# State-space long convolution, then a quantized gated feed-forward with residual

A Trainium2 kernel in raw Bass, and a series of changes to it. Each change is traced through the code, then its result is given.

The kernel builds a convolution kernel per head, stores it in `k_back`, and reads it back as Toeplitz blocks with which the tensor engine convolves sixteen tiles of 128 rows. Each convolved tile is masked by length, quantized, turned into `q_t`, multiplied by rounded gate and up weights, passed through a squared ReLU, quantized again into `inter_q`, turned into `i_t`, and multiplied by the down weights before the residual is added. Sync, scalar and GpSimd queues issue the loads and stores, the tensor engine runs transposes and matmuls into PSUM banks, and the scalar and vector engines evacuate and scale them. The sync, tensor, scalar and vector engines each run their own copy of `body` through `iterations`, with two tiles peeled at each end of a runtime loop. Counting semaphores, raised by the producing instruction and compared with counts that mostly follow the tile number, order the shared buffers and banks.

## The inputs

The reference program's inputs, by name, type and shape:

~~~text
x: float32 [64, 32, 512]
itok_B_8_3872: int32 [64]
L0_cond_log_dt: float32 [32]
L0_cond_C: float32 [32, 64, 2]
L0_cond_log_A_real: float32 [32, 64]
L0_cond_A_imag: float32 [32, 64]
L0_cond_D: float32 [32]
L0_ffn_w_gate: float32 [1376, 512]
L0_ffn_w_up: float32 [1376, 512]
L0_ffn_w_down: float32 [512, 1376]
L0_ffn_s_gate: float32 [1]
L0_ffn_s_up: float32 [1]
L0_ffn_s_down: float32 [1]
~~~

## The kernel

This version passes the check below. Parts that the changes do not touch are left out, as marked.

~~~python
from contextlib import ExitStack
import concourse.bass as bass
from concourse import mybir
P = 128
ALU = mybir.AluOpType
ACT = mybir.ActivationFunctionType
AX = mybir.AxisListType
BF16 = mybir.dt.bfloat16
F32 = mybir.dt.float32
I32 = mybir.dt.int32
I16 = mybir.dt.int16
ROUND = 1.5 * 2.0 ** 23
EPS = 1e-5
SQRT7 = 7.0 ** 0.5
LOG2E = 1.4426950408889634
LN2_HI, LN2_LO = 0.693145751953125, 1.42860677e-06
TWO_PI = (6.28125, 0.0019352436065673828, 6.3618434e-08)
HALF_PI = 1.5707963267948966
def adaln_ffn(nc, x, length, log_dt, C, log_A_real, A_imag, Dskip,
              w_gate, w_up, w_down, s_gate, s_up, s_down, out):
    B, H, L = x.shape
    N = log_A_real.shape[1]
    I = w_gate.shape[0]
    assert B * 2 == P and L == 4 * P and N * 2 == P and w_gate.shape[1] == L
    T = B * H // P
    KB = L // P
    IB = -(-I // P)
    IR = I - (IB - 1) * P
    HG = H // 2
    JB = 32
    JA = L // JB
    CH = [(0, 416), (416, 512), (928, I - 928)]
    NC = len(CH)
    IG = -(-IB // 2)
    SPLIT = 6
    IT_SPLIT = 6
    k_back = nc.dram_tensor("k_back", [H, L + P], F32, kind="Internal")
    with ExitStack() as ctx:
        def sb(name, shape, dt=F32):
            return ctx.enter_context(nc.sbuf_tensor(name, shape, dt))
        def psum(name):
            return ctx.enter_context(nc.psum_tensor(name, [P, 512], F32))
        def sem(name):
            return ctx.enter_context(nc.semaphore(name))
# ... lines 45 to 51 left out
        DOWN_ACT, DOWN_DVE = (0, 2, 4), (1, 3, 5)
        COPY_ACT, COPY_DVE = (5, 7, 9, 11), (0, 1, 2, 3, 4, 6, 8, 10)
        def down_bank(g):
            return conv_ps if g in DOWN_DVE else down_ps
# ... lines 56 to 116 left out
        gu_scale = [sb(f"gu_scale{p}", [P, 2]) for p in range(2)]
        q_t = [sb(f"q_t{p}", [P, KB, P], BF16) for p in range(2)]
        g2 = [sb(f"g2_{p}", [P, 512]) for p in range(2)]
        inter = sb("inter", [P, I])
        imax = sb("imax", [P, NC])
        gamma = sb("gamma", [P, 1])
        gam127 = sb("gam127", [P, 1])
        iscale = sb("iscale", [P, 1])
        oscale = [sb(f"oscale{p}", [P, 1]) for p in range(2)]
        inter_q = sb("inter_q", [P, I], I16)
        i_t = sb("i_t", [P, IB, P], BF16)
        o_sb = [sb(f"o_sb{p}", [P, L]) for p in range(2)]
        y_low = y_r[:].bitcast(BF16)[:, ::2]
        pt = [inter[:, i * HG * JB // 2:(i + 1) * HG * JB // 2] for i in range(4)]
        steps_i = o_sb[0][:].bitcast(I32)
        par_loaded = sem("par_loaded")
        d_loaded = sem("d_loaded")
        dve_summed = sem("dve_summed")
        rest_loaded = sem("rest_loaded")
        w_loaded = [[sem(f"w_loaded{m}{i}") for i in range(2)] for m in range(3)]
        x_loaded = [sem(f"x_loaded{p}") for p in range(2)]
        res_loaded = [sem(f"res_loaded{p}") for p in range(2)]
        toep_loaded = [sem(f"toep_loaded{p}") for p in range(2)]
        stored = [sem(f"stored{p}") for p in range(2)]
        k_zeroed = sem("k_zeroed")
        k_stored = [sem(f"k_stored{i}") for i in range(3)]
        pool_step = sem("pool_step")
# ... lines 144 to 175 left out
        gu_done = sem("gu_done")
        relu_done = sem("relu_done")
        g2_ready = sem("g2_ready")
        inter_ready = sem("inter_ready")
        inter_quant = sem("inter_quant")
        last_quant = sem("last_quant")
        it_turned = sem("it_turned")
        it_act_copied = sem("it_act_copied")
        it_dve_copied = sem("it_dve_copied")
        down_done = sem("down_done")
        out_ready = sem("out_ready")
        def wait(eng, s, v):
            if not isinstance(v, int) or v > 0:
                eng.wait_ge(s, v)
        def weight_part(m, i):
            first, n = (SPLIT * P, I) if m == 2 else (SPLIT, IB)
            cut = slice(0, first) if i == 0 else slice(first, n)
            return (slice(None), slice(None), cut) if m == 2 else (slice(None), cut, slice(None))
        def in_dram(t, tile, half):
            return t[:, bass.ds(2 * tile + half, 1), :].rearrange("b h s -> b (h s)")
        def half_rows(half):
            return slice(half * B, (half + 1) * B)
        LOOP0, LOOP1 = 2, T - 2
        def iterations(eng, body, last=T):
            for m in range(LOOP0):
                body(m, m // 2, m % 2, m)
            with eng.Fori(LOOP0 // 2, LOOP1 // 2) as i:
                for p in range(2):
                    body(2 * i + p, i, p, None)
            for m in range(LOOP1, last + 1):
                body(m, m // 2, m % 2, m)
        def inner_blocks(k):
            m, g = k // IG, k % IG
            c0, c1 = 2 * g * P, min((2 * g + 2) * P, I)
            bank = wt_ps[k % 4][:].bitcast(I16).rearrange("p (k c) -> p k c", k=KB)
            return (gate_t, up_t)[m][:, :, c0:c1], bank[:, :, 0:c1 - c0]
        def down_blocks(g):
            c, bank = 2 * g, down_bank(g)[:].bitcast(I16)
            if c < IB - 1:
                return down_t[:, c:c + 2, :], bank.rearrange("p (c o) -> p c o", c=2)
            return down_t[0:IR, c, :], bank[0:IR, 0:L]
        PAR_LOADS, REST_LOADS = 5, 5
        K_EARLY = 4
        K_PARTS = [(0, 0, K_EARLY), (0, K_EARLY, HG), (1, 0, HG)]
        block = ctx.enter_context(nc.Block())
        @block.sync
        def _(sp):
# ... lines 223 to 226 left out
            ):
                sp.dma_start(dst, src).then_inc(par_loaded, 16)
            def load_x(tile, p):
                for half in range(2):
                    sp.dma_start(x_in[p][half_rows(half), :], in_dram(x, tile, half)).then_inc(x_loaded[p], 16)
            def load_inner(m, w):
                full = w[0:(IB - 1) * P, :].rearrange("(c p) k -> p c k", p=P)
                sp.dma_start(raw[m][:, 0:SPLIT, :], full[:, 0:SPLIT, :]).then_inc(w_loaded[m][0], 16)
                sp.dma_start(raw[m][:, SPLIT:IB - 1, :], full[:, SPLIT:, :]).then_inc(w_loaded[m][1], 16)
                sp.dma_start(raw[m][0:IR, IB - 1, :], w[(IB - 1) * P:I, :]).then_inc(w_loaded[m][1], 16)
            load_inner(0, w_gate)
            load_x(0, 0)
# ... lines 239 to 241 left out
            for i in range(2):
                s = weight_part(2, i)
                sp.dma_start(raw[2][s], down_rows[s]).then_inc(w_loaded[2][i], 16)
            sp.wait_ge(zeros_ready, 1)
            for g in range(2):
                heads = k_back.ap()[g * HG:(g + 1) * HG]
                sp.dma_start(heads[:, L:L + P], zeros[:]).then_inc(k_zeroed, 16)
            def load_toep(tile, p):
                src = bass.AP(k_back, (2 * tile) * (L + P), [[1, P], [L + P, 2], [1, L]])
                sp.dma_start(toep[p][:], src).then_inc(toep_loaded[p], 16)
            def store_k(i):
                g, h0, h1 = K_PARTS[i]
                sp.wait_ge(k_ready, i + 1)
                dst = k_back.ap()[g * HG + h0:g * HG + h1, 0:L].rearrange("h (a b) -> a h b", b=JB)
                sp.dma_start(dst, k_sb[32 * i:32 * i + JA, h0:h1, :]).then_inc(k_stored[i], 16)
            store_k(0)
            sp.wait_ge(k_zeroed, 32)
            sp.wait_ge(k_stored[0], 16)
            load_toep(0, 0)
            load_toep(1, 1)
            store_k(1)
            store_k(2)
            sp.wait_ge(k_stored[1], 16)
            sp.wait_ge(k_stored[2], 16)
            def body(m, j, p, k):
                n = m + 2
                if k is None or k < T - 2:
                    sp.wait_ge(xt_turned, n - 1)
                    load_x(n, p)
                    sp.wait_ge(conv_done, n - 1)
                    load_toep(n, p)
                if k is None or k >= 2:
                    sp.wait_ge(out_ready, m - 1)
                    for half in range(2):
                        sp.dma_start(in_dram(out, m - 2, half), o_sb[p][half_rows(half), :]).then_inc(stored[p], 16)
                if k is None or k < T:
                    for half in range(2):
                        sp.dma_start(x_res[p][half_rows(half), :], in_dram(x, m, half)).then_inc(res_loaded[p], 16)
            iterations(sp, body, T + 1)
            for p in range(2):
                sp.wait_ge(stored[p], 32 * (T // 2))
        @block.gpsimd
        def _(pool):
# ... lines 285 to 298 left out
            def step(ins):
                ins.then_inc(pool_step, 1)
                steps_done[0] += 1
                pool.wait_ge(pool_step, steps_done[0])
            def both(a):
                return a.broadcast_to([P, 2, HG])
# ... lines 305 to 321 left out
        def _(pe):
# ... lines 323 to 327 left out
            mm.then_inc(par_turned, 1)
            def mean(m):
                if m < 2:
                    pe.wait_ge(w_summed, 2 * (m + 1))
                else:
                    pe.wait_ge(w_summed, 5)
                    pe.wait_ge(dve_summed, 1)
                wait(pe, winv_ready, m)
                for i in range(2):
                    mm = pe.matmul(down_ps[:, m:m + 1], averaging[:], wsum[:, m, i:i + 1],
                                   start=(i == 0), stop=(i == 1))
                mm.then_inc(w_mean_ps, 1)
            def xt(n, j, p):
                pe.wait_ge(x_loaded[p], 32 * (j + 1))
                wait(pe, xt_copied, n)
                wait(pe, it_act_copied, n - 2)
                for i in range(KB):
                    mm = pe.transpose(tr_act_ps[:, i * P:(i + 1) * P], x_in[p][:, i * P:(i + 1) * P], ident[:])
                mm.then_inc(xt_turned, 1)
            def conv(n, j, p):
                pe.wait_ge(xt_copied, n + 1)
                pe.wait_ge(toep_loaded[p], 16 * (j + 1))
                wait(pe, y_masked, n)
                for i in range(KB):
                    for half in range(2):
                        mm = pe.matmul(conv_ps[half * B:(half + 1) * B, 0:L - i * P],
                                       x_t[:, i, half * B:(half + 1) * B], toep[p][:, half, i * P:L],
                                       start=(i == 0), stop=(i == KB - 1))
                mm.then_inc(conv_done, 1)
            def qt(n):
                pe.wait_ge(y_rounded, n + 1)
                wait(pe, q_copied, n)
                wait(pe, it_dve_copied, n - 1)
                for i in range(KB):
                    mm = pe.transpose(tr_dve_ps[:, i * P // 2:(i + 1) * P // 2].bitcast(BF16),
                                      y_low[:, i * P:(i + 1) * P], ident_bf[:])
                mm.then_inc(q_turned, 1)
            def copied(k):
                if k in COPY_ACT:
                    pe.wait_ge(w_act_copied, COPY_ACT.index(k) + 1)
                else:
                    pe.wait_ge(w_dve_copied, COPY_DVE.index(k) + 1)
            def turn_inner(m, g0, groups):
                for g in groups:
                    k = g0 + g
                    pe.wait_ge(w_rounded[m][0 if 2 * g + 2 <= SPLIT else 1], 1)
                    if k >= 4:
                        copied(k - 4)
                    bank = wt_ps[k % 4][:].bitcast(BF16).rearrange("p (k c) -> p k c", k=KB)
                    for c in range(2 * g, min(2 * g + 2, IB)):
                        r = P if c < IB - 1 else IR
                        o = (c - 2 * g) * P
                        for i in range(KB):
                            mm = pe.transpose(bank[:, i, o:o + r], w_bits[m][0:r, c, i * P:(i + 1) * P],
                                              ident_bf[0:r, 0:r])
                    mm.then_inc(w_turned, 1)
            def turn_down(g):
                pe.wait_ge(w_rounded[2][0 if 2 * g + 2 <= SPLIT else 1], 1)
                if g in DOWN_DVE:
                    pe.wait_ge(y_masked, 3)
                    wait(pe, down_dve_copied, DOWN_DVE.index(g))
                else:
                    wait(pe, down_act_copied, DOWN_ACT.index(g))
                bank = down_bank(g)[:].bitcast(BF16).rearrange("p (c o) -> p c o", c=2)
                for c in range(2 * g, min(2 * g + 2, IB)):
                    r = P if c < IB - 1 else IR
                    for i in range(KB):
                        mm = pe.transpose(bank[0:r, c - 2 * g, i * P:(i + 1) * P],
                                          w_bits[2][:, i, c * P:c * P + r], ident_bf[:])
                mm.then_inc(down_turned, 1)
            def keep_clock(n):
                for _ in range(n):
                    pe.matmul(conv_ps[:], ident_bf[:], steps[:, 0:L // 2].bitcast(BF16), start=True, stop=True)
            mean(0)
            pe.wait_ge(ident_ready, 1)
            pe.wait_ge(par_copied, 1)
            turn_inner(0, 0, range(3))
            xt(0, 0, 0)
            keep_clock(4)
            pe.wait_ge(tables_ready, 1)
            def k_head(i, h):
                g = K_PARTS[i][0]
                dst = tr_dve_ps[32 * i:32 * i + JA, h * JB:(h + 1) * JB]
                return pe.matmul(dst, ka[g][:, h], kb[g][:, h], start=True, stop=True)
            for h in range(K_EARLY):
                mm = k_head(0, h)
            mm.then_inc(k_summed, 1)
            mean(1)
            pe.wait_ge(tables_ready, 2)
            for h in range(HG):
                k_head(2, h)
                if h >= K_EARLY:
                    mm = k_head(1, h)
            mm.then_inc(k_summed, 1)
            keep_clock(4)
            turn_inner(0, 0, range(3, IG))
            turn_inner(1, IG, range(0, 3))
# ... lines 425 to 431 left out
            def products(m, p, c, k):
                c0, cn = CH[c]
                bank = (NC * p + c) % 2
                pe.wait_ge(q_copied, m + 1)
                if k == 0:
                    pe.wait_ge(w_dve_copied, len(COPY_DVE))
                    pe.wait_ge(w_act_copied, len(COPY_ACT) if c else COPY_ACT.index(IG + 1) + 1)
                wait(pe, relu_done, NC * m + c - 1)
                wait(pe, inter_ready, NC * m + c - 1)
                for i in range(KB):
                    pe.matmul(gate_ps[bank][:, 0:cn], q_t[p][:, i, :], gate_t[:, i, c0:c0 + cn],
                              start=(i == 0), stop=(i == KB - 1))
                    mm = pe.matmul(up_ps[bank][:, 0:cn], q_t[p][:, i, :], up_t[:, i, c0:c0 + cn],
                                   start=(i == 0), stop=(i == KB - 1))
                mm.then_inc(gu_done, 1)
            def turn_inter(m, k):
                if k == T:
                    pe.wait_ge(y_masked, T)
                    keep_clock(8)
                    pe.wait_ge(last_quant, 1)
                else:
                    pe.wait_ge(inter_quant, m)
                pe.wait_ge(xt_copied, m + 2 if k is None else min(k + 2, T))
                for c in range(IT_SPLIT):
                    mm = pe.transpose(tr_act_ps[:, c * P // 2:(c + 1) * P // 2].bitcast(BF16),
                                      inter_q[:, c * P:(c + 1) * P].bitcast(BF16), ident_bf[:])
                mm.then_inc(it_turned, 1)
                if k == T:
                    pe.wait_ge(inter_quant, m)
                pe.wait_ge(q_copied, m + 1 if k is None else min(k + 1, T))
                for c in range(IT_SPLIT, IB):
                    r = P if c < IB - 1 else IR
                    o = (c - IT_SPLIT) * P // 2
                    mm = pe.transpose(tr_dve_ps[0:r, o:o + P // 2].bitcast(BF16),
                                      inter_q[:, c * P:c * P + r].bitcast(BF16), ident_bf[:])
                mm.then_inc(it_turned, 1)
            def down(m, k):
                pe.wait_ge(it_act_copied, m)
                if k == 1:
                    pe.wait_ge(down_act_copied, len(DOWN_ACT))
                    pe.wait_ge(down_dve_copied, len(DOWN_DVE))
                wait(pe, out_ready, m - 1)
                for c in range(IB):
                    if c == IT_SPLIT:
                        pe.wait_ge(it_dve_copied, m)
                    r = P if c < IB - 1 else IR
                    mm = pe.matmul(down_ps[:], i_t[0:r, c, :], down_t[0:r, c, :],
                                   start=(c == 0), stop=(c == IB - 1))
                mm.then_inc(down_done, 1)
            def body(m, j, p, k):
                if k is None or k < T:
                    products(m, p, 0, k)
                if k is None or k >= 1:
                    turn_inter(m, k)
                if k == 1:
                    turn_down(0)
                if k is None or k < T:
                    products(m, p, 1, k)
                    if k == 0:
                        mean(2)
                    if k == 1:
                        turn_down(1)
                    products(m, p, 2, k)
                    if k == 1:
                        turn_down(2)
                if k is None or k < T - 2:
                    xt(m + 2, j + 1, p)
                if k == 1:
                    turn_down(3)
                    qt(m + 1)
                    turn_down(4)
                    turn_down(5)
                if k is None or k >= 1:
                    down(m, k)
                if k is None or (k < T - 1 and k != 1):
                    qt(m + 1)
                if k is None or k < T - 2:
                    conv(m + 2, j + 1, p)
            iterations(pe, body)
        @block.scalar
        def _(act):
            def weight_sum(m, i):
                act.wait_ge(w_loaded[m][i], 16 if m == 2 or i == 0 else 32)
                nc.scalar.activation(w_bits[m][weight_part(m, i)], raw[m][weight_part(m, i)], ACT.Abs,
                                     accum_out=wsum[:, m, i:i + 1]).then_inc(w_summed, 1)
            def weight_round(m, i):
                act.wait_ge(winv_ready, m + 1)
                cut = weight_part(m, i)
                nc.scalar.activation(w_int[m][cut], raw[m][cut], ACT.Copy,
                                     scale=winv[:, m:m + 1]).then_inc(w_rounded[m][i], 1)
            def weight_copy(k):
                act.wait_ge(w_turned, k + 1)
                dst, src = inner_blocks(k)
                nc.scalar.activation(dst, src, ACT.Sign).then_inc(w_act_copied, 1)
            def down_copy(g):
                act.wait_ge(down_turned, g + 1)
                dst, src = down_blocks(g)
                nc.scalar.activation(dst, src, ACT.Sign).then_inc(down_act_copied, 1)
            def xt_copy(n):
                act.wait_ge(xt_turned, n + 1)
                nc.scalar.copy(x_t[:].rearrange("p k t -> p (k t)"), tr_act_ps[:]).then_inc(xt_copied, 1)
            def y_sum(n, p):
                act.wait_ge(y_masked, n + 1)
                wait(act, q_turned, n)
                nc.scalar.activation(y_r[:], y[:], ACT.Abs, accum_out=ysum[p][:]).then_inc(y_summed, 1)
            def y_round(n):
                act.wait_ge(yscale_ready, n + 1)
                nc.scalar.activation(y_r[:], y[:], ACT.Identity, bias=round_col[:],
                                     scale=yscale[:]).then_inc(y_rounded, 1)
            for g in range(2):
                act.dma_start(ldt_in[:, g:g + 1],
                              log_dt[g * HG:(g + 1) * HG].rearrange("(h a) -> h a", a=1)).then_inc(par_loaded, 16)
            act.wait_ge(zeros_ready, 2)
            for i in range(3):
                g, h0, h1 = K_PARTS[i]
                last = 32 * i + JA - 1
                act.dma_start(d_tail[last:last + 1, h0:h1, JB - 1],
                              Dskip[g * HG + h0:g * HG + h1].rearrange("(a h) -> a h", a=1),
                              allow_slow_non_contiguous=True).then_inc(d_loaded, 16)
            act.wait_ge(dve_consts, 1)
            nc.scalar.activation(warm[:], round_col[:], ACT.Abs)
            weight_sum(0, 0)
# ... lines 554 to 567 left out
            def body(m, j, p, k):
                def relu_square(c):
                    cn = CH[c][1]
                    bank = (NC * p + c) % 2
                    act.wait_ge(gu_done, NC * m + c + 1)
                    wait(act, inter_ready, NC * m + c - 1)
                    nc.scalar.activation(g2[bank][:, 0:cn], gate_ps[bank][:, 0:cn], ACT.Relu,
                                         scale=gu_scale[p][:, 0:1]).then_inc(relu_done, 1)
                    act.wait_ge(relu_done, NC * m + c + 1)
                    nc.scalar.activation(g2[bank][:, 0:cn], g2[bank][:, 0:cn],
                                         ACT.Square).then_inc(g2_ready, 1)
                if k is None or k < T:
                    act.wait_ge(yscale_ready, m + 1)
                    relu_square(0)
                if k is None or k < T - 1:
                    y_sum(m + 1, 1 - p)
                if k == 1:
                    down_copy(0)
                if k is None or k >= 1:
                    act.wait_ge(it_turned, 2 * m - 1)
                    nc.scalar.copy(i_t[:, 0:IT_SPLIT, :].rearrange("p c t -> p (c t)"),
                                   tr_act_ps[:, 0:IT_SPLIT * P // 2].bitcast(I16)).then_inc(it_act_copied, 1)
                if k is None or k < T:
                    relu_square(1)
                if k is None or k < T - 1:
                    y_round(m + 1)
                if k is None or k < T:
                    relu_square(2)
                if k == 1:
                    down_copy(2)
                if k is None or k < T - 2:
                    xt_copy(m + 2)
                if k == 0:
                    weight_round(2, 0)
                if k == 1:
                    down_copy(4)
            iterations(act, body)
        @block.vector
        def _(dve):
            v = nc.vector
            count = [0]
            def mark(ins):
                ins.then_inc(dve_step, 1)
                count[0] += 1
                return count[0]
            def after(n):
                dve.wait_ge(dve_step, n)
            def step(ins):
                after(mark(ins))
            v.memset(f[:, :, :, 0], 0.0)
            v.memset(round_col[:], ROUND)
            for m in range(2):
                v.memset(raw[m][IR:P, IB - 1, :], 0.0)
            v.memset(averaging[:], 1.0 / (I * L)).then_inc(dve_consts, 1)
            v.memset(zeros[:], 0.0).then_inc(zeros_ready, 1)
            v.memset(d_tail[:], 0.0).then_inc(zeros_ready, 1)
            dve.wait_ge(pool_consts, 3)
            v.tensor_copy(steps[:], steps_i)
            v.tensor_copy(ident_bf[:], ident[:]).then_inc(ident_ready, 1)
            dve.wait_ge(par_loaded, 16 * PAR_LOADS)
            v.tensor_copy(par_in[:, 2], c_in[:, :, :, 0])
            v.tensor_copy(par_in[:, 3], c_in[:, :, :, 1])
            v.tensor_copy(par_in[:, 4], ldt_in[:].rearrange("h (g a) -> h g a", a=1).broadcast_to([HG, 2, N])
                          ).then_inc(par_packed, 1)
            dve.wait_ge(par_turned, 1)
            v.tensor_copy(par[:].rearrange("p i h -> p (i h)"), tr_act_ps[:, 0:5 * HG]).then_inc(par_copied, 1)
            dve.wait_ge(par_copied, 1)
            FACT = [1.0]
            for d in range(1, 8):
# ... lines 637 to 757 left out
            def weight_mean(m, step):
                dve.wait_ge(w_mean_ps, m + 1)
                v.tensor_copy(wscale[:, m:m + 1], down_ps[:, m:m + 1])
                step(v.tensor_scalar(weps[:, m:m + 1], down_ps[:, m:m + 1], EPS, None, ALU.add))
                v.reciprocal(winv[:, m:m + 1], weps[:, m:m + 1]).then_inc(winv_ready, 1)
# ... lines 763 to 785 left out
            def weight_copy(k):
                dve.wait_ge(w_turned, k + 1)
                dst, src = inner_blocks(k)
                v.tensor_scalar(dst, src, -1.0, 1.0, ALU.max, ALU.min).then_inc(w_dve_copied, 1)
            def weight_round(m, i):
                cut = weight_part(m, i)
                v.tensor_scalar(w_int[m][cut], raw[m][cut], winv[:, m:m + 1], None,
                                ALU.mult).then_inc(w_rounded[m][i], 1)
            def down_copy(g):
                dve.wait_ge(down_turned, g + 1)
                dst, src = down_blocks(g)
                v.tensor_scalar(dst, src, -1.0, 1.0, ALU.max, ALU.min).then_inc(down_dve_copied, 1)
            def y_mask(n):
                dve.wait_ge(conv_done, n + 1)
                v.scalar_tensor_tensor(out=y[:], in0=steps[:], scalar=lens[:], in1=conv_ps[:, ::-1],
                                       op0=ALU.is_lt, op1=ALU.mult).then_inc(y_masked, 1)
            def y_scale(n, p, step):
                dve.wait_ge(y_summed, n + 1)
                v.tensor_scalar(beta[p][:], ysum[p][:], 1.0 / L, None, ALU.mult)
                step(v.tensor_scalar(ybe[:], ysum[p][:], 1.0 / L, EPS, ALU.mult, ALU.add))
                step(v.reciprocal(yinv[:], ybe[:]))
                v.tensor_scalar(gu_scale[p][:], wscale[:, 0:2], beta[p][:], None, ALU.mult)
                v.tensor_scalar(yscale[:], yinv[:], SQRT7, None, ALU.mult).then_inc(yscale_ready, 1)
            def q_copy(n, p):
                dve.wait_ge(q_turned, n + 1)
                v.tensor_scalar(q_t[p][:].rearrange("p k t -> p (k t)"), tr_dve_ps[:, 0:L // 2].bitcast(I16),
                                -8.0, 7.0, ALU.max, ALU.min).then_inc(q_copied, 1)
            def k_copy(i):
                g, h0, h1 = K_PARTS[i]
                dve.wait_ge(k_summed, min(i, 1) + 1)
                rows_i = slice(32 * i, 32 * i + JA)
                bank = tr_dve_ps[rows_i, :].rearrange("a (h b) -> a h b", b=JB)
                v.tensor_tensor(k_sb[rows_i, h0:h1, :], bank[:, h0:h1, ::-1], d_tail[rows_i, h0:h1, :],
                                ALU.add).then_inc(k_ready, 1)
            weight_copy(0)
            dve.wait_ge(d_loaded, 48)
            k_copy(0)
            dve.wait_ge(winv_ready, 1)
            weight_round(0, 1)
            weight_mean(1, step)
            weight_copy(1)
            weight_copy(2)
            dve.wait_ge(rest_loaded, 16 * REST_LOADS)
            v.tensor_copy(lens[:], len_i[:])
            step(v.tensor_tensor(wscale[:, 0:2], wscale[:, 0:2], scl[:, 0:2], ALU.mult))
# ... lines 831 to 840 left out
            y_mask(1)
            dve.wait_ge(w_loaded[2][1], 16)
            v.tensor_reduce(wsum[:, 2, 1:2], raw[2][weight_part(2, 1)], AX.XY, ALU.add,
                            apply_absolute_value=True).then_inc(dve_summed, 1)
            STEPS = 6
            BEFORE = [count[0]]
            def body(m, j, p, k):
                done = [0]
                def step(ins):
                    ins.then_inc(dve_step, 1)
                    done[0] += 1
                    dve.wait_ge(dve_step, BEFORE[0] + done[0] if k is not None
                                else BEFORE[0] + STEPS * (m - LOOP0) + done[0])
                def gated(c):
                    c0, cn = CH[c]
                    bank = (NC * p + c) % 2
                    dve.wait_ge(g2_ready, NC * m + c + 1)
                    v.scalar_tensor_tensor(out=inter[:, c0:c0 + cn], in0=up_ps[bank][:, 0:cn],
                                           scalar=gu_scale[p][:, 1:2], in1=g2[bank][:, 0:cn],
                                           op0=ALU.mult, op1=ALU.mult).then_inc(inter_ready, 1)
                    dve.wait_ge(inter_ready, NC * m + c + 1)
                    return v.tensor_reduce(imax[:, c:c + 1], inter[:, c0:c0 + cn], AX.X, ALU.max,
                                           apply_absolute_value=True)
                if k is None or 1 <= k < T:
                    dve.wait_ge(inter_quant, m)
                if k is None or k < T:
                    gated(0)
                if k is None or k < T - 1:
                    y_scale(m + 1, 1 - p, step)
                if k == 0:
                    weight_mean(2, step)
                    dve.wait_ge(winv_ready, 3)
                    v.scalar_tensor_tensor(out=wscale_dn[:], in0=wscale[:, 2:3], scalar=1.0 / 127.0,
                                           in1=scl[:, 2:3], op0=ALU.mult, op1=ALU.mult)
                if k is None or k >= 1:
                    dve.wait_ge(it_turned, 2 * m)
                    nb = IB - 1 - IT_SPLIT
                    v.tensor_copy(i_t[:, IT_SPLIT:IB - 1, :].rearrange("p c t -> p (c t)"),
                                  tr_dve_ps[:, 0:nb * P // 2].bitcast(I16))
                    v.tensor_copy(i_t[0:IR, IB - 1, :], tr_dve_ps[0:IR, nb * P // 2:(nb + 1) * P // 2].bitcast(I16)
                                  ).then_inc(it_dve_copied, 1)
                if k is None or k < T:
                    gated(1)
                if k == 0:
                    weight_round(2, 1)
# ... lines 886 to 890 left out
                    step(gated(2))
                if k is None or k < T - 1:
                    q_copy(m + 1, 1 - p)
                if k is None or k < T:
                    step(v.tensor_reduce(gamma[:], imax[:], AX.X, ALU.max))
                    v.tensor_scalar(oscale[p][:], gamma[:], wscale_dn[:], None, ALU.mult)
                    step(v.tensor_scalar(gam127[:], gamma[:], EPS, 1.0 / 127.0, ALU.add, ALU.mult))
                    step(v.reciprocal(iscale[:], gam127[:]))
                    if k != T - 1:
                        v.tensor_scalar(inter_q[:], inter[:], iscale[:], None, ALU.mult).then_inc(inter_quant, 1)
                    else:
                        for cut, ready in ((slice(0, IT_SPLIT * P), last_quant), (slice(IT_SPLIT * P, I), inter_quant)):
                            v.tensor_scalar(inter_q[:, cut], inter[:, cut], iscale[:], None,
                                            ALU.mult).then_inc(ready, 1)
                if k == 1:
                    down_copy(5)
                if k is None or k >= 1:
                    dve.wait_ge(down_done, m)
                    before = (m - 1) // 2 if k is not None else (j - 1 + p)
                    dve.wait_ge(res_loaded[1 - p], 32 * (before + 1))
                    if k is None or before > 0:
                        dve.wait_ge(stored[1 - p], 32 * before)
                    v.scalar_tensor_tensor(out=o_sb[1 - p][:], in0=down_ps[:], scalar=oscale[1 - p][:],
                                           in1=x_res[1 - p][:], op0=ALU.mult, op1=ALU.add).then_inc(out_ready, 1)
# ... lines 915 to 923 left out
_INS = ['x', 'itok_B_8_3872', 'L0_cond_log_dt', 'L0_cond_C', 'L0_cond_log_A_real', 'L0_cond_A_imag', 'L0_cond_D',
        'L0_ffn_w_gate', 'L0_ffn_w_up', 'L0_ffn_w_down', 'L0_ffn_s_gate', 'L0_ffn_s_up', 'L0_ffn_s_down']
_OUTS = [((64, 32, 512), 'float32')]
def kernel(**inputs):
# ... lines 928 to 933 left out
    for name in _INS:
        a = _np.ascontiguousarray(inputs[name])
        arrays[f"in_{name}_dram"] = a
        args.append(nc.dram_tensor(f"in_{name}_dram", a.shape, _mybir.dt.from_np(a.dtype), kind="ExternalInput").ap())
    for i, (shape, dtype) in enumerate(_OUTS):
        dt = _mybir.dt.from_np(_np.dtype(dtype))
        args.append(nc.dram_tensor(f"out_{i}_dram", shape, dt, kind="ExternalOutput").ap())
# ... lines 941 to 944 left out
~~~

## The check

Each version is built for the chip and then run in the instruction-level simulator with its race detector on. The run must end, and the outputs must be finite and agree with the reference within bounds. A version can fail by a data race (a PSUM bank conflict among them), a semaphore race, a deadlock, NaN or inf, wrong values, a read of memory that it has not written, or a refusal by the build. The simulator fills memory that was never written with NaN and refuses most reads of bytes that still belong to an earlier tile.

## Change 1, to the kernel above

This one passes the check and is taken as given; a later change starts from it.

~~~diff
--- before.py
+++ after.py
@@ -182,6 +182,7 @@
         it_turned = sem("it_turned")
         it_act_copied = sem("it_act_copied")
         it_dve_copied = sem("it_dve_copied")
+        it_loaded = sem("it_loaded")
         down_done = sem("down_done")
         out_ready = sem("out_ready")
         def wait(eng, s, v):
@@ -197,12 +198,7 @@
             return slice(half * B, (half + 1) * B)
         LOOP0, LOOP1 = 2, T - 2
         def iterations(eng, body, last=T):
-            for m in range(LOOP0):
-                body(m, m // 2, m % 2, m)
-            with eng.Fori(LOOP0 // 2, LOOP1 // 2) as i:
-                for p in range(2):
-                    body(2 * i + p, i, p, None)
-            for m in range(LOOP1, last + 1):
+            for m in range(last + 1):
                 body(m, m // 2, m % 2, m)
         def inner_blocks(k):
             m, g = k // IG, k % IG
~~~

## Change 2, to the kernel above

~~~diff
--- before.py
+++ after.py
@@ -371,8 +371,7 @@
                 for g in groups:
                     k = g0 + g
                     pe.wait_ge(w_rounded[m][0 if 2 * g + 2 <= SPLIT else 1], 1)
-                    if k >= 4:
-                        copied(k - 4)
+                    wait(pe, w_act_copied if k % 2 else w_dve_copied, (k - 4) // 2 + 1)
                     bank = wt_ps[k % 4][:].bitcast(BF16).rearrange("p (k c) -> p k c", k=KB)
                     for c in range(2 * g, min(2 * g + 2, IB)):
                         r = P if c < IB - 1 else IR
@@ -384,7 +383,7 @@
             def turn_down(g):
                 pe.wait_ge(w_rounded[2][0 if 2 * g + 2 <= SPLIT else 1], 1)
                 if g in DOWN_DVE:
-                    pe.wait_ge(y_masked, 3)
+                    pe.wait_ge(y_masked, 2)
                     wait(pe, down_dve_copied, DOWN_DVE.index(g))
                 else:
                     wait(pe, down_act_copied, DOWN_ACT.index(g))
@@ -402,8 +401,8 @@
             pe.wait_ge(ident_ready, 1)
             pe.wait_ge(par_copied, 1)
             turn_inner(0, 0, range(3))
+            mean(1)
             xt(0, 0, 0)
-            keep_clock(4)
             pe.wait_ge(tables_ready, 1)
             def k_head(i, h):
                 g = K_PARTS[i][0]
@@ -412,7 +411,6 @@
             for h in range(K_EARLY):
                 mm = k_head(0, h)
             mm.then_inc(k_summed, 1)
-            mean(1)
             pe.wait_ge(tables_ready, 2)
             for h in range(HG):
                 k_head(2, h)
~~~

The change picks the semaphore in `turn_inner` by the parity of `k`, lowers the `y_masked` wait in `turn_down` to 2, moves `mean(1)` earlier and drops one `keep_clock(4)`. Two things are to be checked: whether each new `turn_inner` wait covers copy `k - 4` without depending on later transposes, and whether `y_masked` at 2 means `conv_ps` has no unread result when `turn_down` writes it.

`COPY_ACT` is `(5, 7, 9, 11)`, and the scalar `weight_copy` first runs `act.wait_ge(w_turned, k + 1)`, so the earliest scalar copy needs `w_turned` at 6. `turn_inner` raises `w_turned` once per `k`. For `k` from 0 to 3 the new count is at most 0 and `wait` emits nothing. For `k` of 4 it asks `w_dve_copied` for 1, which is copy 0.

In `turn_inner(0, 0, range(3, IG))`, `k` of 5 asks `w_act_copied` for (5 - 4) // 2 + 1 = 1, although copy 1 is in `COPY_DVE`. `w_turned` then stands at 5. The tensor engine waits for a scalar copy, copy 5 waits for the sixth increment, and that increment follows the transposes behind the tensor engine's own wait. The vector engine's copy 6 needs 7. The circle is closed.

The `y_masked` wait is weakened as well. `conv(2)` already waits for 2, so by itself the new wait no longer keeps `turn_down(1)` from overwriting `conv_ps` before `y_mask(2)` reads it. It lies in the `k == 1` body, which the tensor engine never reaches.

Verdict: it deadlocks.

Result: the version deadlocked.

~~~text
DeadlockException: Deadlock detected!
simulate(): machine quiescent with 35 timeline(s) still parked — deadlock:
  core 0 I-1075: parked on SemWait { wait: SyncWait { sync_type: semaphore, id: 145, ant_name: Some("w_turned"), wait_mode: sem_ge_imm, wait_value: Some(6), wait_reg: None }, receive_overhead_ns: 8 }
  core 0 I-1077: parked on DeviceAcquire { device: Engine { engine: Activation, component: WAIT_STAGE }, role: OTHER, parts: DeviceParts { mask: 65535, mode: 0 } }
  core 0 I-1079: parked on DeviceAcquire { device: Engine { engine: Activation, component: WAIT_STAGE }, role: OTHER, parts: DeviceParts { mask: 65535, mode: 0 } }
  core 0 I-1081: parked on DeviceAcquire { device: Engine { engine: Activation, component: WAIT_STAGE }, role: OTHER, parts: DeviceParts { mask: 65535, mode: 0 } }
[cut]
~~~

## Change 3, on top of change 1

~~~diff
--- before.py
+++ after.py
@@ -123,7 +123,8 @@
         gam127 = sb("gam127", [P, 1])
         iscale = sb("iscale", [P, 1])
         oscale = [sb(f"oscale{p}", [P, 1]) for p in range(2)]
-        inter_q = sb("inter_q", [P, I], I16)
+        inter_q = sb("inter_q", [P, IB * P], I16)
+        it_int = sb("it_int", [P, IB, P], I16)
         i_t = sb("i_t", [P, IB, P], BF16)
         o_sb = [sb(f"o_sb{p}", [P, L]) for p in range(2)]
         y_low = y_r[:].bitcast(BF16)[:, ::2]
@@ -261,6 +262,10 @@
             sp.wait_ge(k_stored[2], 16)
             def body(m, j, p, k):
                 n = m + 2
+                if 1 <= k < T:
+                    sp.wait_ge(inter_quant, m)
+                    wait(sp, it_dve_copied, m - 1)
+                    sp.dma_start_transpose(it_int[:], inter_q[:]).then_inc(it_loaded, 16)
                 if k is None or k < T - 2:
                     sp.wait_ge(xt_turned, n - 1)
                     load_x(n, p)
@@ -336,7 +341,6 @@
             def xt(n, j, p):
                 pe.wait_ge(x_loaded[p], 32 * (j + 1))
                 wait(pe, xt_copied, n)
-                wait(pe, it_act_copied, n - 2)
                 for i in range(KB):
                     mm = pe.transpose(tr_act_ps[:, i * P:(i + 1) * P], x_in[p][:, i * P:(i + 1) * P], ident[:])
                 mm.then_inc(xt_turned, 1)
@@ -440,21 +444,17 @@
                     mm = pe.matmul(up_ps[bank][:, 0:cn], q_t[p][:, i, :], up_t[:, i, c0:c0 + cn],
                                    start=(i == 0), stop=(i == KB - 1))
                 mm.then_inc(gu_done, 1)
-            def turn_inter(m, k):
-                if k == T:
-                    pe.wait_ge(y_masked, T)
-                    keep_clock(8)
-                    pe.wait_ge(last_quant, 1)
-                else:
-                    pe.wait_ge(inter_quant, m)
-                pe.wait_ge(xt_copied, m + 2 if k is None else min(k + 2, T))
+            def turn_last():
+                pe.wait_ge(y_masked, T)
+                keep_clock(8)
+                pe.wait_ge(last_quant, 1)
+                pe.wait_ge(xt_copied, T)
                 for c in range(IT_SPLIT):
                     mm = pe.transpose(tr_act_ps[:, c * P // 2:(c + 1) * P // 2].bitcast(BF16),
                                       inter_q[:, c * P:(c + 1) * P].bitcast(BF16), ident_bf[:])
                 mm.then_inc(it_turned, 1)
-                if k == T:
-                    pe.wait_ge(inter_quant, m)
-                pe.wait_ge(q_copied, m + 1 if k is None else min(k + 1, T))
+                pe.wait_ge(inter_quant, T)
+                pe.wait_ge(q_copied, T)
                 for c in range(IT_SPLIT, IB):
                     r = P if c < IB - 1 else IR
                     o = (c - IT_SPLIT) * P // 2
@@ -462,13 +462,16 @@
                                       inter_q[:, c * P:c * P + r].bitcast(BF16), ident_bf[:])
                 mm.then_inc(it_turned, 1)
             def down(m, k):
-                pe.wait_ge(it_act_copied, m)
+                if k == T:
+                    pe.wait_ge(it_act_copied, 1)
+                else:
+                    pe.wait_ge(it_dve_copied, m)
                 if k == 1:
                     pe.wait_ge(down_act_copied, len(DOWN_ACT))
                     pe.wait_ge(down_dve_copied, len(DOWN_DVE))
                 wait(pe, out_ready, m - 1)
                 for c in range(IB):
-                    if c == IT_SPLIT:
+                    if c == IT_SPLIT and k == T:
                         pe.wait_ge(it_dve_copied, m)
                     r = P if c < IB - 1 else IR
                     mm = pe.matmul(down_ps[:], i_t[0:r, c, :], down_t[0:r, c, :],
@@ -477,8 +480,8 @@
             def body(m, j, p, k):
                 if k is None or k < T:
                     products(m, p, 0, k)
-                if k is None or k >= 1:
-                    turn_inter(m, k)
+                if k == T:
+                    turn_last()
                 if k == 1:
                     turn_down(0)
                 if k is None or k < T:
@@ -579,8 +582,9 @@
                     y_sum(m + 1, 1 - p)
                 if k == 1:
                     down_copy(0)
-                if k is None or k >= 1:
-                    act.wait_ge(it_turned, 2 * m - 1)
+                if k == T:
+                    act.wait_ge(it_turned, 1)
+                    act.wait_ge(down_done, T - 1)
                     nc.scalar.copy(i_t[:, 0:IT_SPLIT, :].rearrange("p c t -> p (c t)"),
                                    tr_act_ps[:, 0:IT_SPLIT * P // 2].bitcast(I16)).then_inc(it_act_copied, 1)
                 if k is None or k < T:
@@ -612,6 +616,7 @@
                 after(mark(ins))
             v.memset(f[:, :, :, 0], 0.0)
             v.memset(round_col[:], ROUND)
+            v.memset(inter_q[:, I:IB * P], 0)
             for m in range(2):
                 v.memset(raw[m][IR:P, IB - 1, :], 0.0)
             v.memset(averaging[:], 1.0 / (I * L)).then_inc(dve_consts, 1)
@@ -868,8 +873,13 @@
                     dve.wait_ge(winv_ready, 3)
                     v.scalar_tensor_tensor(out=wscale_dn[:], in0=wscale[:, 2:3], scalar=1.0 / 127.0,
                                            in1=scl[:, 2:3], op0=ALU.mult, op1=ALU.mult)
-                if k is None or k >= 1:
-                    dve.wait_ge(it_turned, 2 * m)
+                if 1 <= k < T:
+                    dve.wait_ge(it_loaded, 16 * m)
+                    wait(dve, down_done, m - 1)
+                    v.tensor_copy(i_t[:], it_int[:]).then_inc(it_dve_copied, 1)
+                if k == T:
+                    dve.wait_ge(it_turned, 2)
+                    dve.wait_ge(down_done, T - 1)
                     nb = IB - 1 - IT_SPLIT
                     v.tensor_copy(i_t[:, IT_SPLIT:IB - 1, :].rearrange("p c t -> p (c t)"),
                                   tr_dve_ps[:, 0:nb * P // 2].bitcast(I16))
@@ -893,8 +903,11 @@
                     step(v.tensor_scalar(gam127[:], gamma[:], EPS, 1.0 / 127.0, ALU.add, ALU.mult))
                     step(v.reciprocal(iscale[:], gam127[:]))
                     if k != T - 1:
-                        v.tensor_scalar(inter_q[:], inter[:], iscale[:], None, ALU.mult).then_inc(inter_quant, 1)
+                        if k >= 1:
+                            dve.wait_ge(it_loaded, 16 * m)
+                        v.tensor_scalar(inter_q[:, 0:I], inter[:], iscale[:], None, ALU.mult).then_inc(inter_quant, 1)
                     else:
+                        dve.wait_ge(it_loaded, 16 * (T - 1))
                         for cut, ready in ((slice(0, IT_SPLIT * P), last_quant), (slice(IT_SPLIT * P, I), inter_quant)):
                             v.tensor_scalar(inter_q[:, cut], inter[:, cut], iscale[:], None,
                                             ALU.mult).then_inc(ready, 1)
~~~

The change turns `inter_q` by a DMA transpose into `it_int`, copied to `i_t` by the vector engine, for all tiles but the last, which keeps the tensor-engine path. Two things are to be checked: whether the DMA accepts these operands and leaves column block `c` of `inter_q` transposed in `it_int[:, c, :]`, and whether `it_loaded`, `it_dve_copied` and `down_done` protect `inter_q`, `it_int` and `i_t` from early overwriting.

The transpose is issued by `sp`, writes SBUF, reads 128 partitions and has `I16` on both sides. The Trainium skill's DMA page asks for an SP or ACT queue, an SBUF destination, 2-byte elements (it names bf16 and fp16) and partitions in multiples of 16. It gives an X-bar tile a free dim of 128, and the destination has 128 partitions and `IB` blocks, so each 128 columns of the `IB * P` become the 128 partitions of one block, `it_int[:, c, :]`. Columns from `I` on are zeroed by the memset; quantization writes `0:I`.

At `m` from 1 to 15, for tile m - 1, `sp` waits for `inter_quant` m and `it_dve_copied` m - 1, so `it_int` is free. The vector engine rewrites `inter_q` only after `it_loaded` 16 * m, the full count. Its copy into `i_t` waits for `down_done` m - 1, and `down(m, k)` waits for `it_dve_copied` m.

At `k == T` both copies into `i_t` wait for `down_done` 15, and `down` waits for `it_act_copied` 1 and `it_dve_copied` 16. `turn_last` writes `tr_act_ps` after `xt_copied` 16, so no `xt` meets its reader.

Verdict: it passes the check.

Result: the version passed the check.

## Change 4, on top of change 3

~~~diff
--- before.py
+++ after.py
@@ -357,7 +357,6 @@
             def qt(n):
                 pe.wait_ge(y_rounded, n + 1)
                 wait(pe, q_copied, n)
-                wait(pe, it_dve_copied, n - 1)
                 for i in range(KB):
                     mm = pe.transpose(tr_dve_ps[:, i * P // 2:(i + 1) * P // 2].bitcast(BF16),
                                       y_low[:, i * P:(i + 1) * P], ident_bf[:])
~~~

The change removes from `qt` the wait on `it_dve_copied`, in the version where only `turn_last` transposes `inter_q` on the tensor engine. Two things are to be checked: whether every read of `tr_dve_ps` that can be pending when `qt` writes it is covered by `q_copied` or an earlier wait, and whether `turn_last` writes `tr_dve_ps` only after the last `q_copy` and with no later `qt`.

`wait` emits nothing for a count of 0 or less, so the removed line acted only from `qt(2)` on. There `wait(pe, q_copied, n)` covers the read by `q_copy(n - 1)`. The `k_copy` reads are over too: `conv(2)`, ahead of `qt(2)` on the tensor engine, waits for `toep_loaded[0]` 32, and `sp` issues that load after `k_stored[1]` and `k_stored[2]`, whose stores waited for `k_ready` 2 and 3. The removed counts, 1 to 14, were raised by `v.tensor_copy(i_t[:], it_int[:])`, which does not touch `tr_dve_ps`. `y_rounded` n + 1 already implies `y_scale(n)`, which stands directly before that copy in the vector body.

`turn_last` runs at `k == T`, 16, and waits for `q_copied` 16, which `q_copy(15)` raises at `k` of 14. The last `qt` is `qt(15)`, also at `k` of 14 under `k < T - 1`. The skill's tensor-engine page has matmuls complete in program order, so `turn_last` writes after it, and its reader waits for `it_turned` 2 with no `qt` following.

Verdict: it passes the check.

Result: the version passed the check.
